# A change to a kernel

A Trainium2 kernel in raw Bass. Each change is traced through the code before it is run; then its result is given, and at the end why.

## The inputs

From the reference program:

~~~python
kernel_name = 'mk_metaformer_d2_conv_nchw256_r4_a5b920'
~~~

The reference program's inputs, by name, type and shape:

~~~text
x: float32 [16, 64, 56, 56]
L0_conv_w_l: float32 [1, 16, 3, 3, 3]
L0_conv_b_l: float32 [1]
L0_conv_w_r: float32 [1, 16, 3, 3, 3]
L0_conv_b_r: float32 [1]
L0_ffn_Wg: float32 [64, 8]
L0_ffn_bg: float32 [8]
L0_ffn_W1: float32 [8, 64, 256]
L0_ffn_b1: float32 [8, 256]
L0_ffn_W2: float32 [8, 256, 64]
L0_ffn_b2: float32 [8, 64]
L1_conv_weights: float32 [36864, 1]
L1_conv_real_scaling_factor: float32 [1, 64, 1, 1]
L1_ffn_Wr: float32 [64, 8]
L1_ffn_br: float32 [8]
L1_ffn_W1: float32 [8, 64, 128]
L1_ffn_b1: float32 [8, 128]
L1_ffn_W2: float32 [8, 128, 64]
L1_ffn_b2: float32 [8, 64]
L1_ffn_gamma: float32 [64]
L1_ffn_beta: float32 [64]
~~~

## The kernel

This version passes the check below. Parts that the changes do not touch are left out, as marked.

~~~python
from contextlib import ExitStack
import concourse.bass as bass
from concourse import mybir
F32 = mybir.dt.float32
F32R = mybir.dt.float32r
BF16 = mybir.dt.bfloat16
I32 = mybir.dt.int32
ALU = mybir.AluOpType
ACT = mybir.ActivationFunctionType
AX = mybir.AxisListType
P = 128
T, C, HH, WW = 16, 64, 56, 56
PIX = HH * WW
NP = T // 2
ROWS = 8
KT = HH // ROWS
NT = NP * KT
TW = ROWS * WW
SUB = 4
GW = TW // SUB
HALF = 16
# ... lines 22 to 29 left out
ST = 32
DT = NT - ST
CHUNK = 8
NCH = ST // CHUNK
CG = CHUNK * SUB * 2
NPR = E * (E - 1) // 2
BT = 256
NB = -(-((ST * TW * 2 + NPR * (BT - 1)) // BT) // 4) * 4
ROWW = C + 2
SUBW = 2 * ROWW + 2 * E
PWC = H0 + 2 * CH0 * C + 2 * CH0 + 1
ZF = NB * BT * ROWW // P // NT
# ... lines 42 to 44 left out
def build(nc, A, out):
    top = ExitStack()
    semaphores = []
    def sem(ctx, name):
        s = ctx.enter_context(nc.semaphore(name))
        semaphores.append(s)
        return s
    def sbuf(ctx, name, shape, dt=F32):
        return ctx.enter_context(nc.sbuf_tensor(name, shape, dt))
    def psum(ctx, name, shape, dt=F32):
# ... lines 55 to 61 stand in the diff
    WT = dram("scr_wtok", [DT, 2 * E, TW])
    ROWS_OF = dram("scr_rows", [ST, GW, SUB * SUBW])
    XS = dram("scr_sorted", [NB * BT, ROWW])
    YS = dram("scr_sorted_out", [NB * BT, C])
    PID = dram("scr_pair_of_block", [GW, 2], I32)
    XN4 = dram("scr_xn4", [NT, P, TW])
    IDX = dram("scr_idx", [NP, 4], I32)
    WSEL = dram("scr_wsel", [NP, 4])
# ... lines 70 to 74 left out
    def tile(x, n):
        return x[:, bass.ds(n, 1), :].rearrange("p o w -> p (o w)")
    def exists(n):
        return not isinstance(n, int) or 0 <= n < NT
    def rows(ap):
        return ap.rearrange("p (r w) -> p r w", w=WW)
    def wait(engine, s, value):
        if not isinstance(value, int) or value > 0:
            engine.wait_ge(s, value)
# ... lines 84 to 87 left out
    def every_tile(engine, step, unit, lag):
        for i in units(engine, NT // unit):
            for m in range(unit):
                step(unit * i + m, m)
        for m in range(lag):
            step(NT + m, m)
    class Norm:
        def __init__(self, ctx, tag, nx, nv, depth=2, group=0, xc=None, split=None):
# ... lines 96 to 99 left out
            if split:
                self.sq_hi = sbuf(ctx, tag + "_sq_hi", [P, depth, TW], F32R)
                self.sq_lo = sbuf(ctx, tag + "_sq_lo", [P, depth, TW], F32R)
                self.squared_hi, self.squared_lo = sem(ctx, tag + "_squared_hi"), sem(ctx, tag + "_squared_lo")
# ... lines 104 to 108 left out
            self.centred, self.squared, self.var_ready, self.seeded = (
                sem(ctx, tag + s) for s in ("_centred", "_squared", "_var_ready", "_seeded"))
            self.seed_squared, self.q_done, self.g_done, self.normed = (
                sem(ctx, tag + s) for s in ("_seed_squared", "_q_done", "_g_done", "_normed"))
# ... lines 113 to 118 left out
        def pe_centre(self, pe, n, m, x):
            b = self.at(m, self.nx)
            wait(pe, self.normed, self.freed(n, m, self.nx))
# ... lines 122 to 170 left out
        def dve_scale(self, dve, n, m, dst, accum=None, half_gamma=-0.5):
            dve.wait_ge(self.g_done, n + 1)
            xc, g = self.xc[:, self.at(m, self.nx), 0:TW], self.g[:, self.at(m, self.depth)]
            dve.scalar_tensor_tensor(out=dst, in0=xc, scalar=half_gamma, in1=g, op0=ALU.mult, op1=ALU.mult,
                                     accum_out=accum).then_inc(self.normed, 1)
        def dve_norm(self, dve, n, m, eps, dst, accum=None):
            self.dve_newton(dve, n, m, eps)
            self.dve_scale(dve, n, m, dst, accum)
    with top:
        moe0 = ExitStack()
        gates = ExitStack()
        pb = [sbuf(gates, f"gate_rows{h}", [4 * GM, HH + 2, WW]) for h in range(2)]
# ... lines 183 to 188 stand in the diff
            SW = TW // 4
            gw = sbuf(ctx, "gate_w", [P, 3, GS])
            xn = sbuf(ctx, "xn1", [P, 4, TW])
            gp = sbuf(ctx, "gate_part", [P, 2, 4, SW])
            gps = psum(ctx, "gate_psum", [P, 2, 512])
            ln = Norm(ctx, "ln1", 4, 2)
            zero = sbuf(ctx, "zero", [P, ZF])
            zero_set, cleared = sem(ctx, "p1_zero"), sem(ctx, "p1_cleared")
            consts, eps_set, x_in, added = (sem(ctx, "p1_" + s) for s in ("consts", "eps", "x", "added"))
            part_ready, part_copied = sem(ctx, "p1_part"), sem(ctx, "p1_part_copied")
            xn_stored = [sem(ctx, f"p1_xn_stored{b}") for b in range(4)]
            gp_stored = [sem(ctx, f"p1_gp_stored{b}") for b in range(2)]
            with nc.Block() as block:
                @block.sync
                def _(sp):
# ... lines 204 to 226 stand in the diff
                    sp.dma_start(gw[:], A["gate_w"]).then_inc(consts, 16)
# ... lines 228 to 242 stand in the diff
                        h, jj = divmod(j, 4)
                        sp.dma_start(pb[h][GM * jj:GM * (jj + 1), 1:HH + 1, :].rearrange("p (x r) w -> p x (r w)", r=2),
                                     GPART[KT * j:KT * (j + 1)].rearrange("k (q g) w -> g (k q) w", g=GS)[0:GM])\
                            .then_inc(loaded, 16)
                    sp.wait_ge(cleared, 16 * NT)
                    for b in range(4):
                        sp.wait_ge(xn_stored[b], 32 * NT // 4)
                    for b in range(2):
                        sp.wait_ge(gp_stored[b], 16 * NT // 8)
                @block.tensor
                def _(pe):
                    pe.wait_ge(consts, 48)
                    def gate(n, m):
                        pe.wait_ge(ln.normed, n + 1)
                        wait(pe, part_copied, n - 1)
                        for tap in (1, 0, 2):
                            to, fro = slice(max(0, 1 - tap), WW - max(0, tap - 1)), slice(max(0, tap - 1), WW - max(0, 1 - tap))
                            for q in range(4):
                                o = rows(gps[GS * q:GS * (q + 1), m % 2, 0:SW])
                                src = rows(xn[:, m % 4, SW * q:SW * (q + 1)])
                                mm = pe.matmul(o[:, :, to], gw[:, tap, :], src[:, :, fro], start=(tap == 1), stop=(tap == 2))
                        mm.then_inc(part_ready, 1)
                    def step(n, m):
                        if exists(n):
                            if isinstance(n, int):
                                pe.wait_ge(x_in, 16 if n == 0 else 32)
                            elif m == 0:
                                pe.wait_ge(x_in, 2 * n + 32)
                            ln.pe_centre(pe, n, m, tile(X, n))
                        if exists(n - 1):
                            ln.pe_var(pe, n - 1, m - 1)
                        if exists(n - 3):
                            gate(n - 3, m - 3)
                    every_tile(pe, step, UNIT, 3)
                @block.scalar
                def _(act):
                    act.wait_ge(eps_set, 2)
                    def copy_part(n, m):
                        act.wait_ge(part_ready, n + 1)
                        if m % 4 == 0:
                            wait(act, gp_stored[m // 4], 2 * (n - m))
                        act.activation(gp[:, m // 4, m % 4], gps[:, m % 2, 0:SW], ACT.Copy).then_inc(part_copied, 1)
                    def step(n, m):
                        if exists(n):
                            ln.act_square(act, n, m)
                        if exists(n - 1):
                            ln.act_seed(act, n - 1, m - 1, 0)
                        if exists(n - 4):
                            copy_part(n - 4, (m - 4) % UNIT)
                    every_tile(act, step, UNIT, 4)
                @block.vector
                def _(dve):
                    dve.memset(EPS[:, 0:1], EPS_C).then_inc(eps_set, 1)
                    dve.memset(EPS[:, 1:2], EPS_T).then_inc(eps_set, 1)
                    def step(n, m):
                        ln.dve_newton(dve, n, m, EPS_C)
                        wait(dve, xn_stored[m % 4], 8 * (n - m % 4))
                        wait(dve, part_ready, n - 3)
                        wait(dve, added, n - 3)
                        ln.dve_scale(dve, n, m, xn[:, m % 4])
                    every_tile(dve, step, UNIT, 0)
                @block.gpsimd
                def _(pool):
                    pool.memset(zero[:], 0.0).then_inc(zero_set, 1)
                    def step(n, m):
                        pool.wait_ge(ln.normed, n + 1)
                        x = tile(X, n)
                        pool.tensor_tensor(x, x, xn[:, m % 4], ALU.add).then_inc(added, 1)
# ... lines 311 to 330 stand in the diff
                            sp.dma_start(Z[KT:KT + NT].rearrange("(f h k) c w -> h k c f w", h=2, k=KT)[h, k],
                                         z[C * h:C * h + C, :, k, :]).then_inc(stored, 16)
                        sp.dma_start(Z[k], pair_rows(NP - 1)[:, k]).then_inc(stored, 16)
                        sp.dma_start(Z[KT + NT + k], pair_rows(0)[:, k]).then_inc(stored, 16)
                    sp.wait_ge(stored, 16 * 4 * KT)
                @block.gpsimd
                def _(pool):
                    pool.memset(gt[:], 0.0).then_inc(zeroed, 1)
                @block.vector
                def _(dve):
# ... lines 341 to 347 stand in the diff
                            dve.tensor_tensor(z[:, f, k], bps[:, f, 0:TW], z[:, f, k], ALU.mult).then_inc(gated, 1)
                @block.tensor
                def _(pe):
                    pe.wait_ge(loaded, 16 * (4 + NP))
                    pe.wait_ge(zeroed, 5)
                    def gate_sum(k):
# ... lines 354 to 362 left out
                    for k in range(KT):
# ... lines 364 to 366 left out
                        for f in range(4):
                            if k >= 1:
                                pe.wait_ge(gated, 4 * (k - 1) + f + 1)
                            pe.matmul(bps[:, f, 0:TW], gbc[:, f, :], gt[:, k % 2], start=True, stop=True).then_inc(spread, 1)
                @block.scalar
                def _(act):
                    act.wait_ge(zeroed, 5)
                    act.wait_ge(loaded, 16 * (4 + NP))
# ... lines 375 to 379 left out
        gates.close()
        LG = sbuf(moe0, "logits", [GW, DT * SUB * 2, E])
        pos = sbuf(moe0, "position", [GW, ST * SUB * 2], I32)
        pw = sbuf(moe0, "pair_weights", [GW, ST * SUB * 2, 2])
        hs = sbuf(moe0, "hidden", [P, 2 * CH0, 2, TW])
        onehot = hs[0:GW].rearrange("p k a w -> p (k a w)").bitcast(BF16)\
            .rearrange("p (c j g) -> p c j g", c=NCH, j=NPR)
        rank = sbuf(moe0, "rank", [GW, NCH, CG])
        ends = sbuf(moe0, "scan_ends", [GW, NCH, NPR])
        gaps = sbuf(moe0, "pair_gap", [GW, NCH * CG])
        lower = sbuf(moe0, "first_is_lower", [GW, NCH * CG])
        move = sbuf(moe0, "moved_rows", [GW, 2, 2, SUB * SUBW])
        sent, fixed = sem(moe0, "p4s_sent"), sem(moe0, "p4s_fixed")
        rows_in = [sem(moe0, f"p4s_rows{b}") for b in range(2)]
        NJ = ST // 2
        EARLY = 2
        def fetch(pool, j):
# ... lines 397 to 403 stand in the diff
                at = ROWW * im + C
                pool.tensor_copy(rows_[:, :, at:at + 2],
                                 pw[:, 16 * j:16 * j + 16, :].rearrange("p (q i) v -> p q i v", i=2)[:, :, im])\
# ... lines 407 to 412 stand in the diff
        with ExitStack() as ctx:
            win = sbuf(ctx, "shifted_and_own", [P, 2, 4, TW])
            sel = sbuf(ctx, "shift_sel", [P, P])
            rg = sbuf(ctx, "rows_gate", [P, SUBW])
            bg = sbuf(ctx, "b_gate", [GW, SUB * 2, E])
            code_of = sbuf(ctx, "pair_code", [GW, NPR])
            xn = sbuf(ctx, "xn2", [P, 4, TW])
            raw = sbuf(ctx, "rows", [GW, 2, SUB, SUBW])
            lgs = sbuf(ctx, "sparse_logits", [GW, 2, CG, E])
# ... lines 422 to 446 left out
            ln = Norm(ctx, "ln2", 3, 2)
            consts, prepared, shifted, added, rows_ready, raw_done, lg_done, rank_done = (
                sem(ctx, "p3_" + s) for s in ("consts", "prepared", "shifted", "added", "rows_ready", "raw", "lg_done", "rank"))
            place_done, counted, thp_done, pid_out = (sem(ctx, "p3_" + s) for s in ("place", "counted", "tanh", "pid"))
            z_in = [sem(ctx, f"p3_z{b}") for b in range(2)]
            xn_stored = [sem(ctx, f"p3_xn_stored{b}") for b in range(4)]
            raw_stored = [sem(ctx, f"p3_raw_stored{b}") for b in range(2)]
# ... lines 454 to 463 left out
            with nc.Block() as block:
                @block.sync
                def _(sp):
                    def load(n, b):
                        def gated(tile_of, a, c0, c1):
                            return Z[tile_of:tile_of + 4, 2 * HALF * a + c0:2 * HALF * a + c1].rearrange("k c w -> c k w")
                        left, right = (0, HALF), (HALF, 2 * HALF)
                        sp.dma_start(win[C:P, b], Z[n + KT:n + KT + 4].rearrange("k c w -> c k w")).then_inc(z_in[b], 16)
                        sp.dma_start(win[0:HALF, b], gated(n + KT, 1, *left)).then_inc(z_in[b], 16)
                        sp.dma_start(win[HALF:2 * HALF, b], gated(n, 1, *right)).then_inc(z_in[b], 16)
                        sp.dma_start(win[2 * HALF:3 * HALF, b], gated(n + 2 * KT, 0, *left)).then_inc(z_in[b], 16)
                        sp.dma_start(win[3 * HALF:C, b], gated(n + KT, 0, *right)).then_inc(z_in[b], 16)
                    sp.dma_start(sel[:], A["shift_sel"]).then_inc(consts, 16)
                    sp.dma_start(rg[:], A["rows_gate"]).then_inc(consts, 16)
                    sp.dma_start(bg[:].rearrange("p s e -> p (s e)"), A["b_gate"].partition_broadcast(GW))\
                        .then_inc(consts, 16)
# ... lines 480 to 489 stand in the diff
                        if 0 <= n - 6 < ST:
                            sp.wait_ge(raw_done, 2 * (n - 6) + 2)
                            sp.dma_start(ROWS_OF[n - 6], raw[:, n % 2].rearrange("p s w -> p (s w)"))\
                                .then_inc(raw_stored[n % 2], 16)
                    for b in range(4):
                        sp.wait_ge(xn_stored[b], 16 * DT // 4)
                    for b in range(2):
                        sp.wait_ge(raw_stored[b], 16 * ST // 2)
                    sp.wait_ge(place_done, PLACE_STEPS)
                    sp.dma_start(PID, pidi[:]).then_inc(pid_out, 16)
                    sp.wait_ge(pid_out, 16)
                @block.gpsimd
                def _(pool):
# ... lines 503 to 515 stand in the diff
                    def shift(n):
                        if n % 4 == 0:
                            pe.wait_ge(z_in[n // 4 % 2], 80 * (n // 8 + 1))
                        pe.matmul(dps[:, 0:TW], sel[:], win[:, n // 4 % 2, n % 4], start=True, stop=True).then_inc(shifted, 1)
                    def count_rows():
                        pe.wait_ge(place_done, COUNT_STEPS)
# ... lines 522 to 529 left out
                    def rows_of(n):
                        pe.wait_ge(ln.normed, n + 1)
                        for h in range(2):
                            wait(pe, raw_done, 2 * n + h - 1)
                            for s in range(2):
                                cols = slice(GW * (2 * h + s), GW * (2 * h + s) + GW)
                                if n < ST:
                                    mm = pe.matmul(rows_half(h)[:, s], xn[:, n % 4, cols], rg[:], start=True, stop=True)
                                else:
                                    mm = pe.matmul(rows_half(h)[:, s, 2 * ROWW:], xn[:, n % 4, cols], rg[:, 2 * ROWW:],
# ... lines 540 to 542 left out
                    for n in range(NT + 4):
                        if 0 <= n - 2 < NT:
                            ln.pe_var(pe, n - 2, n - 2)
                        if n < NT:
                            pe.wait_ge(added, n + 1)
                            ln.pe_centre(pe, n, n, tile(X, n))
# ... lines 549 to 555 left out
                def _(act):
                    def copy_rows(n):
                        wait(act, lg_done, n - 1)
                        wait(act, raw_stored[n % 2], 16 * (min(n, ST) // 2))
                        for h in range(2):
                            act.wait_ge(rows_ready, 2 * n + h + 1)
                            if n < ST:
                                act.activation(raw[:, n % 2, 2 * h:2 * h + 2], rows_half(h), ACT.Copy).then_inc(raw_done, 1)
                            else:
                                act.activation(raw[:, n % 2, 2 * h:2 * h + 2, 2 * ROWW:], rows_half(h)[:, :, 2 * ROWW:],
                                               ACT.Copy).then_inc(raw_done, 1)
                    for n in range(NT + 5):
                        if 0 <= n - 1 < NT:
                            ln.act_square(act, n - 1, n - 1)
                        if 0 <= n - 2 < NT:
                            ln.act_seed(act, n - 2, n - 2, 1)
# ... lines 572 to 577 left out
                def _(dve):
# ... lines 579 to 583 left out
                    def keep_logits(n):
                        dve.wait_ge(raw_done, 2 * n + 2)
                        if n < ST:
                            k = n % CHUNK * SUB * 2
                            to = lgs[:, n // CHUNK % 2, k:k + SUB * 2, :]
                        else:
                            to = LG[:, (n - ST) * SUB * 2:(n - ST + 1) * SUB * 2, :]
                        dve.tensor_tensor(to.rearrange("p (s i) e -> p s (i e)", i=2), raw[:, n % 2, :, 2 * ROWW:],
                                          bg[:].rearrange("p (s i) e -> p s (i e)", i=2), ALU.add).then_inc(lg_done, 1)
                    def norm(n):
                        ln.dve_newton(dve, n, n, EPS_T)
                        wait(dve, rows_ready, 2 * (n - 3))
                        if n - 4 >= ST:
                            dve.wait_ge(xn_stored[n % 4], 16 * ((n - ST) // 4))
                        ln.dve_scale(dve, n, n, xn[:, n % 4])
# ... lines 599 to 644 left out
                    def place_step(s):
# ... lines 646 to 649 left out
                        c, t = divmod(s - BASED, 3)
                        k, v = divmod(s - PLACED, 2)
# ... lines 652 to 706 left out
                    for n in range(NT + 6):
                        if n < NT:
                            x = tile(X, n)
                            dve.wait_ge(shifted, n + 1)
                            dve.tensor_tensor(x, x, dps[:, 0:TW], ALU.add).then_inc(added, 1)
# ... lines 712 to 715 left out
                        c, k = divmod(n - CHUNK - 6, CHUNK)
# ... lines 717 to 723 left out
        G = 2 * SUB * 2
        w1 = sbuf(moe0, "w1", [P, E * H0])
        w2 = sbuf(moe0, "w2", [P, E, CH0, C])
        b1 = sbuf(moe0, "b1", [P, E, CH0])
        b2 = sbuf(moe0, "b2", [P, E])
        S = sbuf(moe0, "tokens", [P, 2, TW])
        WB = sbuf(moe0, "w_bc", [P, 2, E, TW])
        countdown = sbuf(moe0, "countdown", [GW, G, E])
        key = sbuf(moe0, "key", [GW, G, E])
        chosen = sbuf(moe0, "chosen", [GW, 2, G, E])
        rest = sbuf(moe0, "rest", [GW, G, E])
        best = sbuf(moe0, "best", [GW, 2, G])
        first = sbuf(moe0, "first", [GW, G])
        gap = sbuf(moe0, "gap", [GW, G])
        th = sbuf(moe0, "th", [GW, G])
        w12 = sbuf(moe0, "w12", [GW, 2, G])
        ident = sbuf(moe0, "ident", [P, P])
        wst = sbuf(moe0, "w_stage", [GW, 2, SUB, 32])
        wtt = sbuf(moe0, "w_strips", [P, 2, GW])
        wps = psum(moe0, "w_psum", [P, 2, 512])
        consts, prepared, top2_done, tanh_done, transposed, copied = (
            sem(moe0, "p4_" + s) for s in ("consts", "prepared", "top2", "tanh", "transposed", "copied"))
        tok_in = [sem(moe0, f"p4_tok{b}") for b in range(2)]
        wb_in = [sem(moe0, f"p4_wb{b}") for b in range(2)]
        wt_stored = [sem(moe0, f"p4_wt_stored{b}") for b in range(2)]
# ... lines 749 to 755 left out
        def load_tokens(sp, n, b):
            sp.dma_start(S[:, b], XN2[bass.ds(n, 1)].rearrange("o p w -> (o p) w")).then_inc(tok_in[b], 16)
        def load_weights(sp, n, b):
            for a in range(2):
                sp.dma_start(WB[C * a:C * a + C, b], WT[bass.ds(n, 1), E * a:E * a + E]
                             .rearrange("o e w -> (o e) w").partition_broadcast(C)).then_inc(wb_in[b], 16)
        def store_weights(sp, u):
            for b in range(2):
                sp.wait_ge(copied, 2 * u + b + 1)
                for s in range(SUB):
                    sp.dma_start(WT[bass.ds(2 * u + b, 1), :, GW * s:GW * (s + 1)]
# ... lines 767 to 777 left out
        def copy_weights(act, u):
            for b in range(2):
                act.wait_ge(transposed, 2 * u + 2)
                wait(act, wt_stored[b], 16 * SUB * u)
# ... lines 782 to 786 left out
        def top2_step(dve, u, s):
            L = LG[:, bass.ds(u * G, G), :]
# ... lines 789 to 819 left out
        with ExitStack() as ctx:
            pr = sbuf(ctx, "weighted", [P, 2, TW])
            wpb = sbuf(ctx, "block_weights", [P, 4, PWC])
            tkb = sbuf(ctx, "block_rows", [P, 4, 2, ROWW])
# ... lines 824 to 831 left out
            up_done, gelu_done, down_done, weighted, summed = (
                sem(ctx, "p4_" + s) for s in ("up", "gelu", "down", "weighted", "summed"))
            pid_in, turned, turned_in = (sem(ctx, "p4s_" + s) for s in ("pid", "turned", "turned_added"))
            turn, share_done, xs_done, b_up, b_gelu, b_down, ys_done, back, part_done, yo_done = (
                sem(ctx, "p4s_" + s) for s in ("turn", "share", "xs", "up", "gelu", "down", "ys", "back", "part", "yo"))
            wp_in = [sem(ctx, f"p4s_w{b}") for b in range(4)]
            tk_in = [sem(ctx, f"p4s_tok{b}") for b in range(4)]
            y_out = [sem(ctx, f"p4s_y{b}") for b in range(2)]
            got = [sem(ctx, f"p4s_got{b}") for b in range(4)]
            D1 = NU // 2
            ONE = SUB * SUBW
            flat = move[:].rearrange("p b t w -> p (b t w)")
            def gathered(k):
                return flat[:, (k % 4) * SUB * 2 * C:(k % 4 + 1) * SUB * 2 * C]
# ... lines 846 to 858 left out
            def every_block(engine, step):
                for i in range(2):
                    for m in range(4):
                        step(4 * i + m, m)
                with engine.Fori(2, NB // 4 - 2) as i:
                    for m in range(4):
                        step(4 * i + m, m)
                for m in range(8):
                    step(NB - 8 + m, m % 4)
                step(NB, 0)
            def turned_at(u, k, late):
                g, r = divmod(16 * (u - D1) + k - 3 - late, 3)
                return g if r == 0 and 0 <= g < ST - 1 else None
# ... lines 872 to 881 stand in the diff
                                       yo[:, n % 2].rearrange("p s c -> p (s c)")).then_inc(y_out[n % 2], 16)
                    for b in range(2):
                        pool.wait_ge(y_out[b], 16 * NB // 2)
                    for k in range(ST):
                        wait(pool, turned, k - 3)
                        for g in range(SUB * 2):
                            i = SUB * 2 * k + g
                            pool.indirect_dma_start(gathered(k)[:, C * g:C * g + C], None, YS,
                                                    bass.IndirectOffsetOnAxis(pos[:, i:i + 1], 0)).then_inc(got[k % 4], 16)
                @block.sync
                def _(sp):
                    def refill(u, b):
                        n = 2 * u + b
                        sp.wait_ge(wt_stored[b], 16 * SUB * (u + 2))
# ... lines 896 to 899 left out
                    def load_rows(n, b):
                        sp.dma_start(tkb[:, b].rearrange("p s w -> p (s w)"),
                                     XS.rearrange("(n p s) c -> n p (s c)", p=P, s=2)[bass.ds(n, 1)]
                                     .rearrange("o p w -> (o p) w")).then_inc(tk_in[b], 16)
                    def load_block(n, b):
                        pair = sp.value_load(pidr[0:1, bass.ds(n, 1)], min_val=0, max_val=NPR - 1)
                        sp.dma_start(wpb[:, b], A["pair_w"][bass.ds(pair, 1)].rearrange("o p w -> (o p) w"))\
                            .then_inc(wp_in[b], 16)
                    def step(n, m):
                        if isinstance(n, int) and n == NB:
                            return
                        if not isinstance(n, int) or n + 5 < NB:
                            sp.wait_ge(share_done, n + 2)
                            sp.wait_ge(turn, n + 2)
                            load_rows(n + 5, (m + 1) % 4)
                        if in_blocks(n + 3):
                            wait(sp, ys_done, n)
                            load_block(n + 3, (m + 3) % 4)
# ... lines 918 to 926 left out
                    for b in range(2):
                        sp.wait_ge(wt_stored[b], 16 * SUB)
                        load_weights(sp, b, b)
                    for u in units(sp, D1 - 1):
                        store_weights(sp, u + 1)
                        for b in range(2):
                            refill(u, b)
                    store_weights(sp, D1)
                    refill(D1 - 1, 0)
                    sp.wait_ge(pid_in, 16)
                    sp.wait_ge(sent, 16 * ST * SUB * 2)
                    for n in range(3):
                        load_rows(n, n)
                        load_block(n, n)
                    load_rows(3, 3)
                    refill(D1 - 1, 1)
                    sp.wait_ge(share_done, 1)
                    sp.wait_ge(turn, 1)
                    load_rows(4, 0)
                    every_block(sp, step)
# ... lines 947 to 951 left out
                def _(pe):
# ... lines 953 to 974 left out
                    def turn_back(g):
                        pe.wait_ge(got[g % 4], 16 * SUB * 2 * (g // 4 + 1))
                        wait(pe, turned_in, g)
                        for s in range(SUB):
# ... lines 979 to 981 left out
                    def body(u, ahead=True, last=False):
                        for k in range(2 * E):
# ... lines 984 to 989 left out
                            elif ahead:
# ... lines 991 to 1026 left out
                    def step(n, m):
                        if in_blocks(n + 2):
                            tokens_wait(n + 2, m + 2)
                        for c in range(CH0):
                            if in_blocks(n + 1):
                                block_up(n + 1, m + 1, c)
                        if in_blocks(n + 2):
                            turn_tokens(n + 2, m + 2)
                        for c in range(CH0):
                            if in_blocks(n):
                                block_down(n, m, c)
                        if in_blocks(n - 1):
                            turn_out(n - 1, (m - 1) % 4)
# ... lines 1040 to 1044 left out
                    body(D1 - 1, ahead=False)
# ... lines 1046 to 1053 left out
                    every_block(pe, step)
# ... lines 1055 to 1057 left out
                    turn_back(ST - 1)
                @block.scalar
                def _(act):
                    def body(u, top2=True, ahead=True):
                        for k in range(4 * E):
                            e, c = divmod(k % SN, CH0)
# ... lines 1064 to 1067 left out
                            if k == 2 * CH0 + 1 and ahead:
# ... lines 1069 to 1082 left out
                    def step(n, m):
                        if in_blocks(n - 1):
                            block_out(n - 1, (m - 1) % 4)
                        for c in range(CH0):
                            if in_blocks(n + 1):
                                block_gelu(n + 1, m + 1, c)
# ... lines 1089 to 1095 left out
                    every_block(act, step)
# ... lines 1097 to 1099 left out
                def _(dve):
# ... lines 1101 to 1104 left out
                    def body(u, top2=True):
                        for k in range(2 * E):
                            b, e = divmod(k, E)
                            n = 2 * u + b
                            x = tile(X, ST + n)
# ... lines 1110 to 1141 left out
                    def step(n, m):
                        if in_blocks(n + 2):
                            keep_tokens(n + 2, m + 2)
                        if in_blocks(n - 1):
                            weigh_rows(n - 1, (m - 1) % 4)
# ... lines 1147 to 1157 left out
                    every_block(dve, step)
                    for u in range(D1, NU):
                        body(u, u + 2 < NU)
                    add_back(ST - 1)
        moe0.close()
        with ExitStack() as ctx:
# ... lines 1164 to 1174 left out
            consts, signed, zeroed, pad_hi_done, pad_lo_done, conv_done, x3_done = (
                sem(ctx, "p5_" + s) for s in ("consts", "signed", "zeroed", "pad_hi", "pad_lo", "conv", "x3"))
            average_ready = sem(ctx, "p5_average")
            stored = [sem(ctx, f"p5_stored{b}") for b in range(2)]
# ... lines 1179 to 1183 left out
            def every_step(engine, step):
                for i in units(engine, NP // 2 - 1):
                    for m in range(V):
                        step(V * i + m, m)
                for m in range(V):
                    step(NT - V + m, m)
            with nc.Block() as block:
                @block.sync
                def _(sp):
# ... lines 1193 to 1195 left out
                    def store(n, m):
                        sp.wait_ge(ln4.normed, n + 1)
                        sp.dma_start(XN4[bass.ds(n, 1)].rearrange("o p w -> (o p) w"), xn4[:, m % 2])\
# ... lines 1199 to 1203 left out
                def _(pe):
                    pe.wait_ge(average_ready, 1)
                    def conv(n, m):
                        pair, k = divmod(m, KT)
# ... lines 1208 to 1210 left out
                        for t9 in range(9):
                            dy, dx = divmod(t9, 3)
# ... lines 1213 to 1219 left out
                    def step(n, m):
                        if exists(n + LEAD):
                            ln3.pe_centre(pe, n + LEAD, m + LEAD, tile(X, n + LEAD))
                        conv(n, m)
                        if exists(n - 2):
                            ln4.pe_var(pe, n - 2, m)
                        if exists(n - 1):
                            centre4(n - 1, m + 1)
                        if exists(n + LEAD):
                            ln3.pe_var(pe, n + LEAD, m + LEAD)
# ... lines 1230 to 1236 left out
                    every_step(pe, step)
# ... lines 1238 to 1241 left out
                def _(act):
                    act.activation(AVGR[:], AVG[:], ACT.Copy).then_inc(average_ready, 1)
                    def step(n, m):
                        if exists(n + LEAD):
                            ln3.act_square(act, n + LEAD, m + LEAD)
                        if exists(n - 2):
                            ln4.act_seed(act, n - 2, m, 1)
                        if exists(n - 1):
                            ln4.act_square(act, n - 1, m + 1)
                        if exists(n + LEAD):
                            ln3.act_seed(act, n + LEAD, m + LEAD, 0)
# ... lines 1253 to 1259 left out
                    every_step(act, step)
# ... lines 1261 to 1264 left out
                def _(dve):
                    for border in borders(pad_hi):
                        dve.memset(border, 0.0).then_inc(zeroed, 1)
                    def norm3(n, m):
                        pair, k = divmod(m, KT)
                        wait(dve, pad_lo_done, n - 1)
                        ln3.dve_norm(dve, n, m, EPS_C, xn3[:, m % 2])
                        dve.wait_ge(ln3.normed, n + 1)
# ... lines 1273 to 1276 left out
                    def norm4(n, m):
                        wait(dve, stored[m % 2], past_stores(n, m))
                        ln4.dve_norm(dve, n, m, EPS_T, xn4[:, m % 2], accum=MSUM[:, bass.ds(n, 1)])
                    def past_stores(n, m):
                        return 8 * (n - m % 2)
                    def step(n, m):
                        if exists(n - 1) and exists(n + LEAD - 1):
                            norm3(n + LEAD - 1, (m + LEAD - 1) % V)
                        dve.wait_ge(conv_done, n + 1)
                        x = tile(X, n)
                        dve.scalar_tensor_tensor(out=x, in0=cps[:, m % 2, 0:TW], scalar=sf[:, 0:1], in1=x,
                                                 op0=ALU.mult, op1=ALU.add).then_inc(x3_done, 1)
                        if exists(n - 2):
                            norm4(n - 2, m)
# ... lines 1291 to 1293 left out
                    every_step(dve, step)
# ... lines 1295 to 1297 left out
                def _(pool):
                    for border in borders(pad_lo):
                        pool.memset(border, 0.0).then_inc(zeroed, 1)
                    def lo3(n, m):
                        pair, k = divmod(m, KT)
# ... lines 1303 to 1308 left out
                    def step(n, m):
                        if exists(n + LEAD):
                            ln3.pool_square_lo(pool, n + LEAD, m + LEAD)
                        if exists(n - 1) and exists(n + LEAD - 1):
                            lo3(n + LEAD - 1, (m + LEAD - 1) % V)
                        if exists(n - 1):
                            ln4.pool_square_lo(pool, n - 1, m + 1)
# ... lines 1316 to 1318 left out
                    every_step(pool, step)
                    ln4.pool_square_lo(pool, NT - 1, 1)
        with ExitStack() as ctx:
            wr = sbuf(ctx, "w_route", [P, E])
            br = sbuf(ctx, "b_route", [NP, 2, E])
            ones = sbuf(ctx, "ones8", [NP, NP])
            ms = sbuf(ctx, "mean", [P, NP])
            ms2 = sbuf(ctx, "mean_scaled", [P, NP])
            names = ("lg", "shift", "ex", "rw", "rs", "ex2", "rank", "beats", "tmp", "iota")
            t3 = {n: sbuf(ctx, "r_" + n, [NP, 2, E]) for n in names}
            mx, sm, ri = (sbuf(ctx, "r_" + n, [NP, 2]) for n in ("mx", "sm", "ri"))
            loads, scale = sbuf(ctx, "r_loads", [NP, E]), sbuf(ctx, "r_scale", [NP, E])
            pick = sbuf(ctx, "r_pick", [NP, 2, 2])
            pidx = sbuf(ctx, "r_pidx", [NP, 2, 2])
            pidi = sbuf(ctx, "r_pidi", [NP, 2, 2], I32)
            dd, ee, wse = (sbuf(ctx, "r_" + n, [NP, 2]) for n in ("dd", "ee", "wse"))
            wsel = sbuf(ctx, "r_wsel", [NP, 2, 2])
            lp = [psum(ctx, f"r_lg{a}", [NP, 512]) for a in range(2)]
            ldp = psum(ctx, "r_ldp", [NP, 512])
            consts, s_v, s_mm, s_a, s_out = (sem(ctx, "p6_" + s) for s in ("consts", "v", "mm", "a", "out"))
# ... lines 1339 to 1425 left out
        with ExitStack() as ctx:
# ... lines 1427 to 1451 left out
            (consts, idx_in, w2_sum, w2_mean, w2_done, b2_mm, b2_a, b2_done, up_done, gelu_done, down_done, u_done,
             squared, var_done, seeded, q_done, q2_done, g_done, normed, scaled, out_done) = (
                sem(ctx, "p7_" + s) for s in (
                    "consts", "idx", "w2sum", "w2mean", "w2", "b2mm", "b2a", "b2", "up", "gelu", "down", "u",
                    "squared", "var", "seeded", "q", "q2", "g", "normed", "scaled", "out"))
            w_in = [sem(ctx, f"p7_w{b}") for b in range(2)]
            tok_in = [[sem(ctx, f"p7_tok{b}_{k}") for k in range(KT)] for b in range(2)]
            stored = [sem(ctx, f"p7_stored{b}") for b in range(2)]
# ... lines 1460 to 1471 left out
            with nc.Block() as block:
                @block.sync
                def _(sp):
                    sp.dma_start(idr[:], IDX.rearrange("(o j) s -> o (j s)", o=1)).then_inc(idx_in, 16)
                    def load_weights(p, b):
                        for q in range(4):
# ... lines 1478 to 1485 left out
                            sp.dma_start(b2r[C * a:C * a + C, b, s:s + 1],
                                         A["b2_l1"][bass.ds(e, 1)].rearrange("o c u -> (o c) u")).then_inc(w_in[b], 16)
# ... lines 1488 to 1495 left out
                    def pair(p, b, last):
# ... lines 1497 to 1501 left out
                        for k in range(KT):
                            if not last:
                                if exists(p - 1):
                                    sp.wait_ge(normed, KT * (p - 1) + k + 1)
# ... lines 1506 to 1612 left out
                def _(dve):
# ... lines 1614 to 1643 left out
                    def finish(p, b, k):
                        n, v = KT * p + k, (KT * b + k) % 2
                        dve.wait_ge(g_done, n + 1)
                        dve.scalar_tensor_tensor(out=nrm[:, v], in0=u[:, b, k], scalar=hgam[:, 0:1], in1=g[:, v],
                                                 op0=ALU.mult, op1=ALU.mult).then_inc(normed, 1)
                        dve.wait_ge(normed, n + 1)
# ... lines 1650 to 1682 left out
        for im in range(2):
# ... lines 1684 to 1703 left out
    for im in range(2):
# ... lines 1705 to 1707 left out
    for im in range(2):
# ... lines 1709 to 1712 left out
    for im in range(2):
# ... lines 1714 to 1754 left out
~~~

## The check

Each version is built for the chip and then run in the instruction-level simulator with its race detector on. The run must end, and the outputs must be finite and agree with the reference within bounds. A version can fail by a data race, a semaphore race, a deadlock, NaN or inf, wrong values, a read of memory that it has not written, or a refusal by the build. The simulator fills memory that was never written with NaN and refuses most reads of bytes that still belong to an earlier tile.

## Change 1, to the kernel above

~~~diff
--- before.py
+++ after.py
@@ -55,7 +55,6 @@
         return ctx.enter_context(nc.psum_tensor(name, shape, dt))
     def dram(name, shape, dt=F32):
         return nc.dram_tensor(name, shape, dt).ap()
-    XLR = dram("scr_xlr", [NT, 4 * HALF, TW])
     GPART = dram("scr_gate_part", [NT, P, TW // 4])
     Z = dram("scr_gated", [NT + 2 * KT, 4 * HALF, TW])
     XN2 = dram("scr_xn2", [DT, P, TW])
@@ -183,6 +182,7 @@
         gs = sbuf(gates, "gate_sel", [4 * GM, 2, 3, 2 * T])
         gb = sbuf(gates, "gate_bias", [2 * T, 1])
         gbc = sbuf(gates, "gate_bc", [P, 4, P])
+        z = sbuf(gates, "gated", [P, 4, KT, TW])
         loaded = sem(gates, "gates_loaded")
         with ExitStack() as ctx:
             UNIT = 8
@@ -204,23 +204,25 @@
                     def load(n, tiles):
                         sp.dma_start(X[:, bass.ds(n, tiles), :], A["x"][bass.ds(n, tiles)].rearrange("k p w -> p k w"))\
                             .then_inc(x_in, 16)
-                    def step(n, m):
-                        if exists(n):
-                            sp.dma_start(XS.rearrange("(p q) c -> p (q c)", p=P)[:, bass.ds(n * ZF, ZF)], zero[:])\
+                    def step(n):
+                        if n < NT:
+                            sp.dma_start(XS.rearrange("(p q) c -> p (q c)", p=P)[:, ZF * n:ZF * (n + 1)], zero[:])\
                                 .then_inc(cleared, 16)
-                        if m == 0 and exists(n) and exists(n - UNIT):
+                        if n % UNIT == 0 and UNIT <= n < NT:
                             sp.wait_ge(x_in, 2 * n + 16)
                             load(n, UNIT)
-                        if exists(n - UNIT):
-                            sp.wait_ge(ln.normed, n - UNIT + 1)
+                        d = n - UNIT
+                        if d >= 0:
+                            j, k = divmod(d, KT)
+                            sp.wait_ge(ln.normed, d + 1)
                             for a in range(2):
-                                sp.dma_start(XLR[bass.ds(n - UNIT, 1), 2 * HALF * a:2 * HALF * (a + 1)]
-                                             .rearrange("o c w -> (o c) w"),
-                                             xn[C * a:C * a + 2 * HALF, m % 4]).then_inc(xn_stored[m % 4], 16)
-                        if m % 4 == 3 and exists(n - UNIT):
-                            sp.wait_ge(part_copied, n - UNIT + 1)
-                            sp.dma_start(GPART[bass.ds(n - UNIT - 3, 4)].rearrange("n p w -> p n w"), gp[:, m // 4])\
-                                .then_inc(gp_stored[m // 4], 16)
+                                to = C * (j % 2) + 2 * HALF * a
+                                sp.dma_start(z[to:to + 2 * HALF, j // 2, k], xn[C * a:C * a + 2 * HALF, d % 4])\
+                                    .then_inc(xn_stored[d % 4], 16)
+                            if d % 4 == 3:
+                                sp.wait_ge(part_copied, d + 1)
+                                sp.dma_start(GPART[d - 3:d + 1].rearrange("n p w -> p n w"), gp[:, d // 4 % 2])\
+                                    .then_inc(gp_stored[d // 4 % 2], 16)
                     sp.dma_start(CEN[:], A["centre"]).then_inc(consts, 16)
                     load(0, 1)
                     sp.dma_start(AVG[:], A["average"]).then_inc(consts, 16)
@@ -228,15 +230,16 @@
                     sp.wait_ge(x_in, 16)
                     load(1, UNIT - 1)
                     sp.wait_ge(zero_set, 1)
-                    every_tile(sp, step, UNIT, 0)
+                    for n in range(NT):
+                        step(n)
                     sp.dma_start(gs[:], A["gate_sel"]).then_inc(loaded, 16)
                     sp.dma_start(gbc[:], A["gate_bc"]).then_inc(loaded, 16)
                     sp.dma_start(gb[0:T, :], A["b_l"].partition_broadcast(T)).then_inc(loaded, 16)
                     sp.dma_start(gb[T:2 * T, :], A["b_r"].partition_broadcast(T)).then_inc(loaded, 16)
                     for j in range(NP):
                         if j == NP - 2:
-                            for m in range(UNIT):
-                                step(NT + m, m)
+                            for n in range(NT, NT + UNIT):
+                                step(n)
                         groups = KT * (j + 1) // 4 + 1 if j < NP - 2 else NT // 4
                         for b in range(2):
                             sp.wait_ge(gp_stored[b], 16 * ((groups + 1 - b) // 2))
@@ -311,20 +314,15 @@
                     every_tile(pool, step, UNIT, 0)
         with ExitStack() as ctx:
             gt = sbuf(ctx, "gates", [P, 2, TW])
-            z = sbuf(ctx, "gated", [P, 4, KT, TW])
             gps = psum(ctx, "gate_sum", [2 * T, 2, 512])
             bps = psum(ctx, "gate_bc_psum", [P, 4, 512])
             zeroed, summed, tanhed, spread, gated, stored = (
                 sem(ctx, "p2_" + s) for s in ("zeroed", "summed", "tanhed", "spread", "gated", "stored"))
-            z_in = sem(ctx, "p2_z_in")
             with nc.Block() as block:
                 def pair_rows(j):
                     return z[C * (j % 2):C * (j % 2) + C, j // 2]
                 @block.sync
                 def _(sp):
-                    for j in range(NP):
-                        sp.dma_start(pair_rows(j), XLR[KT * j:KT * (j + 1)].rearrange("k c w -> c k w"))\
-                            .then_inc(z_in, 16)
                     for k in range(KT):
                         sp.wait_ge(gated, 4 * (k + 1))
                         for h in range(2):
@@ -341,7 +339,6 @@
                     for h in range(2):
                         for r in (0, HH + 1):
                             dve.memset(pb[h][:, r, :], 0.0).then_inc(zeroed, 1)
-                    dve.wait_ge(z_in, 16 * NP)
                     for k in range(KT):
                         for f in range(4):
                             dve.wait_ge(spread, 4 * k + f + 1)
@@ -397,7 +394,7 @@
             wait(pool, sent, 16 * 2 * SUB * 2 * (j - 1))
             pool.dma_start(move[:, j % 2], ROWS_OF[2 * j:2 * j + 2].rearrange("t p w -> p t w"))\
                 .then_inc(rows_in[j % 2], 16)
-        def send(pool, j):
+        def send(pool, j, ahead):
             pool.wait_ge(rows_in[j % 2], 16 * (j // 2 + 1))
             rows_ = move[:, j % 2].rearrange("p t (s w) -> p (t s) w", w=SUBW)
             for im in range(2):
@@ -407,6 +404,8 @@
                     .then_inc(fixed, 1)
             pool.wait_ge(fixed, 2 * j + 2)
             for g in range(16):
+                if g == 8 and j + 1 < NJ:
+                    ahead(j + 1)
                 sub, im = divmod(g, 2)
                 pool.indirect_dma_start(XS, bass.IndirectOffsetOnAxis(pos[:, 16 * j + g:16 * j + g + 1], 0),
                                         rows_[:, sub, ROWW * im:ROWW * im + ROWW], None).then_inc(sent, 16)
@@ -480,10 +479,12 @@
                     sp.dma_start(code_of[:], A["pair_code"].partition_broadcast(GW)).then_inc(consts, 16)
                     sp.dma_start(before[:], A["before"]).then_inc(consts, 16)
                     sp.dma_start(lane[:], A["lane"]).then_inc(consts, 16)
+                    load(0, 0)
                     for n in range(NT + 6):
-                        if n % 4 == 0 and n < NT:
-                            wait(sp, added, n - 4)
-                            load(n, n // 4 % 2)
+                        g = n + 3
+                        if g % 4 == 0 and g < NT:
+                            wait(sp, shifted, g - 4)
+                            load(g, g // 4 % 2)
                         if ST <= n - 5 < NT:
                             sp.wait_ge(ln.normed, n - 4)
                             sp.dma_start(XN2[n - 5 - ST], xn[:, (n - 5) % 4]).then_inc(xn_stored[(n - 5) % 4], 16)
@@ -503,13 +504,13 @@
                     def stored_rows(j):
                         for b in range(2):
                             pool.wait_ge(raw_stored[b], 16 * (j + 1))
-                    stored_rows(0)
-                    fetch(pool, 0)
+                    def fetch_stored(j):
+                        stored_rows(j)
+                        fetch(pool, j)
+                    fetch_stored(0)
                     for j in range(EARLY):
-                        stored_rows(j + 1)
-                        fetch(pool, j + 1)
                         pool.wait_ge(place_done, BASED + 3 * (2 * j // CHUNK) + 3)
-                        send(pool, j)
+                        send(pool, j, fetch_stored)
                 @block.tensor
                 def _(pe):
                     pe.wait_ge(consts, 96)
@@ -872,10 +873,10 @@
             with nc.Block() as block:
                 @block.gpsimd
                 def _(pool):
+                    def fetch_next(j):
+                        fetch(pool, j)
                     for j in range(EARLY, NJ):
-                        if j + 1 < NJ:
-                            fetch(pool, j + 1)
-                        send(pool, j)
+                        send(pool, j, fetch_next)
                     for n in range(NB):
                         pool.wait_ge(yo_done, 2 * n + 2)
                         pool.dma_start(YS.rearrange("(n p s) c -> n p (s c)", p=P, s=2)[n],
~~~

### Trace

1. The diff, in order:
 - `XLR` (DRAM scratch) is removed.
 - `z` [P, 4, KT, TW] moves from the second phase's `ctx` to `gates`, so it is live in phase 1.
 - Phase 1 `sp.step` is unrolled with plain integers. Its stores go from `xn` to `z` instead of to `XLR`; `gp` slots become `d // 4 % 2`. Semaphores that its DMAs raise: `cleared`, `x_in`, `xn_stored`, `gp_stored`.
 - The calls of `step` become `range(NT)` and `range(NT, NT + UNIT)`.
 - Phase 2 loses the load of `z`, the semaphore `z_in` and the vector wait on it.
 - `send` gains `ahead`, called at `g == 8`. It touches `move`, `sent` and `rows_in`.
 - The phase 3 loads of `win` come three iterations earlier and wait on `shifted`, not `added`.
 - Phase 3 and phase 4 pool: the fetch of j+1 moves from before `send(j)` to its middle.

2. Space in phase 1. TW = 448, so one tile is 1792 bytes per partition. `X` has 56 tiles: 100352. `z`: 28 x 1792 = 50176. `pb`: 2 x 58 x 56 x 4 = 25984. `xn` 7168, `gp` 2 x 4 x 112 x 4 = 3584, `gbc` 2048, `gs` 768. `onehot` fits `hs` with E = 8, so NB = 140, ZF = 330 and `zero` is 1320. `gw` is 384 with GS = 32. Sum: 191784, plus `gb` 4. The constants CEN and AVG at 128 columns add 1024, and EPS and MSUM 232: 193044. `Norm.xc` is written by TensorE, which writes PSUM only, so it costs no SBUF. The remaining Norm buffers have depth 2, 3584 bytes each; five would give 210964, against about 208 KiB. Their declarations are left out, so the total is not exact, but the printed lines show no overflow.

3. Does each row of `z` get the bytes that it had before? Before: `pair_rows(j)` = `z[64*(j%2) : +64, j//2]` took tiles 7j..7j+6 in `XLR`, whose rows 32a..32a+31 came from `xn[64a : 64a+32]`. Now d = 0 gives j 0, k 0, rows 0 and 32. d = 27 gives j 3, k 6, rows 64 and 96, slot 1. d = 55 gives j 7, k 6, rows 64 and 96, slot 3. Every partition and slot is written once, by SBUF to SBUF copies of float32 with partitions in dim 0. Mapping equal.

4. Phase 1 counts. Each tile adds 32 to `xn_stored[d % 4]`. The vector engine at n = 4 waits for `8 * 4` = 32, tile 0's two stores. The final `32 * NT // 4` = 448 is 14 tiles x 32. Tile n+4 cannot be stored before its slot is rewritten, so no later store fills the count. `gp`: d = 3 stores slot 0 from tiles 0..3, d = 7 slot 1, as before. `x_in`: n = 8 waits for 32, what tiles 0 and 1..7 gave; n = 48 waits for 112, the total of seven loads. These close.

5. `xn_stored` is waited in full by sync at the end of block 1, while `z` is next read by the vector engine in block 2, with `z_in` gone. Is that ordered? Block 2's pool does `pool.memset(gt[:], 0.0)` with no wait. `gt` now lies where phase 1's `ctx` buffers were, and those were read by other engines, so both rest on the joining of engines between the Blocks. Sync reaches that join only after `sp.wait_ge(xn_stored[b], 32 * NT // 4)`. Nothing in the printed lines lets vector pass it earlier.

6. `win` in phase 3. `load(0, 0)` comes first. At n = 1, g = 4: wait 0, slot 1. At n = 5, g = 8: `wait(sp, shifted, 4)`, slot 0, whose tiles 0..3 are exactly the first four matmuls. At n = 49, g = 52: wait 48, slot 1 held tiles 44..47. The only printed reader of `win` is `pe.matmul(dps..., win[:, n // 4 % 2, n % 4]...)`, and its own completion raises `shifted`. The PE passed `z_in[0]` >= 80 before shifting tile 0, so the second load's 80 cannot meet the first wait. Highest Z row: 52 + 14 + 4 = 70 = NT + 2 KT.

7. Can sync's earlier wait close a cycle? At iteration n it waits for the shift of tile n-2. By then it has stored `xn` up to tile n-6 and raw rows up to n-7, which permits norms up to n-2 and `copy_rows` up to n-5. The PE's exact order of `shift` and `rows_of` is in left-out lines 549 to 555. The loop bounds (NT + 4, `pe_var(n - 2)`) put `rows_of` about four tiles behind, within that allowance. No cycle is shown.

8. `send` and `fetch`. `fetch(j)` begins `wait(pool, sent, 16 * 2 * SUB * 2 * (j - 1))`, that is 256 (j - 1), then writes `move[:, j % 2]`. `send(j)` issues 16 indirect DMAs, each `.then_inc(sent, 16)`: 256 per send, reading `move[:, j % 2]`.
 Before the change, fetch(2) ran before send(1): issued total 256, wait 256. Only all sixteen DMAs of send(0) could meet it.
 Now:
 - Send(0), g = 8: `ahead(1)` waits for 0, so it is skipped; it writes slot 1, which is fresh. Harmless.
 - Send(1): waits `rows_in[1]` >= 16, makes two copies, waits `fixed` >= 4, issues g = 0..7 (+128 possible), then `ahead(2)` waits `sent` >= 256. Issued total is 256 + 128 = 384.

9. Does anything force send(0)'s sixteen DMAs to finish before send(1)'s first eight are issued? The waits between are `rows_in[1]` (a fetch that waited on no `sent`), `fixed`, and `place_done`, which the vector engine raises. None depends on `sent`. The Trainium skill's DMA page says a DMA's 16 engines post their +1 independently, that two DMAs in flight sharing one semaphore can meet a wait meant for the earlier one, and that one queue does not order completion. So `sent` >= 256 can be met by, say, 255 from send(0) and 1 from send(1).

10. What follows: `pool.dma_start(move[:, 0], ROWS_OF[4:6])` may be issued while a late scatter of send(0) still reads those rows. A data race may stand behind the ambiguous wait. It repeats later in phase 4: send(3) calls fetch(4) waiting for 768 with 768 + 128 issued. At the last, j = 15, the guard `j + 1 < NJ` stops it.

11. Could this count style be harmless elsewhere in the code? The waits with numbers above either cover all that was issued or use one semaphore per slot: `x_in` is drained before the next load, `z_in`, `raw_stored`, `got` are split by slot, and `sync` waits `sent` for `16 * ST * SUB * 2` = 4096, the full total. The wait in `fetch` is the one that became partial.

12. Remaining: `fetch_stored(j + 1)` waits `raw_stored` >= 16 (j + 2), which sync supplies unconditionally, so no deadlock. `rows_in[0]` for fetch(2) rises from 16 to 32 after send(0) passed its 16.

13. Weighing: the move of `z` and the earlier `win` loads close. The fault is `wait(pool, sent, 256 * j)` in the middle of `send(j)`, first met at j = 1 in phase 3. Different increments can satisfy it, whatever the timing; an overwrite of `move` may stand behind it. The forecast is a semaphore race on `sent`, with a data race on `move` as the second reading.

Verdict before the run: it fails with a semaphore race (chance of passing: 10 in 100).

### Result

The version failed with a semaphore race.

~~~text
SemaphoreRace: Pool (I-1801) waits for semaphore $129 p4s_sent >= 256, which can be met by Pool (I-1747) (incremented it to 144), Pool (I-1750) (incremented it to 160), Pool (I-1753) (incremented it to 176), Pool (I-1756) (incremented it to 192), Pool (I-1759) (incremented it to 208), Pool (I-1762) (incremented it to 224), Pool (I-1765) (incremented it to 240), Pool (I-1768) (incremented it to 256) and also by Pool (I-1776) (incremented it to 272), Pool (I-1779) (incremented it to 288), Pool (I-1782) (incremented it to 304), Pool (I-1785) (incremented it to 320), Pool (I-1788) (incremented it to 336), Pool (I-1791) (incremented it to 352), Pool (I-1794) (incremented it to 368), Pool (I-1797) (incremented it to 384): on hardware the wait may pass after either.
~~~

## Trying a fix

Steps 8 and 9 found it: `p4s_sent` >= 256 is the wait of `fetch(2)` inside send(1); increments to 144..256 belong to send(0), those to 272..384 to send(1). A repair must count each `move` slot alone, so `sent` is split by `j % 2`, sync's total included.

~~~diff
--- before.py
+++ after.py
@@ -387,10 +387,11 @@
         lower = sbuf(moe0, "first_is_lower", [GW, NCH * CG])
         move = sbuf(moe0, "moved_rows", [GW, 2, 2, SUB * SUBW])
-        sent, fixed = sem(moe0, "p4s_sent"), sem(moe0, "p4s_fixed")
+        sent = [sem(moe0, f"p4s_sent{b}") for b in range(2)]
+        fixed = sem(moe0, "p4s_fixed")
         rows_in = [sem(moe0, f"p4s_rows{b}") for b in range(2)]
         NJ = ST // 2
         EARLY = 2
         def fetch(pool, j):
-            wait(pool, sent, 16 * 2 * SUB * 2 * (j - 1))
+            wait(pool, sent[j % 2], 16 * 2 * SUB * 2 * (j // 2))
             pool.dma_start(move[:, j % 2], ROWS_OF[2 * j:2 * j + 2].rearrange("t p w -> p t w"))\
                 .then_inc(rows_in[j % 2], 16)
@@ -409,5 +410,5 @@
                 sub, im = divmod(g, 2)
                 pool.indirect_dma_start(XS, bass.IndirectOffsetOnAxis(pos[:, 16 * j + g:16 * j + g + 1], 0),
-                                        rows_[:, sub, ROWW * im:ROWW * im + ROWW], None).then_inc(sent, 16)
+                                        rows_[:, sub, ROWW * im:ROWW * im + ROWW], None).then_inc(sent[j % 2], 16)
         with ExitStack() as ctx:
             win = sbuf(ctx, "shifted_and_own", [P, 2, 4, TW])
@@ -936,5 +937,6 @@
                     refill(D1 - 1, 0)
                     sp.wait_ge(pid_in, 16)
-                    sp.wait_ge(sent, 16 * ST * SUB * 2)
+                    for b in range(2):
+                        sp.wait_ge(sent[b], 16 * ST * SUB)
                     for n in range(3):
                         load_rows(n, n)
~~~

When `fetch(j)` waits for 256 * (j // 2) on its slot, exactly j // 2 sends have been issued there, so every one must land before `move[:, j % 2]` is overwritten. Eight sends per slot give 2048, which sync awaits on both. One more semaphore is needed. The risks are a left-out use of `sent` and a second fault in the `z` or `win` changes that the first one hid; a pass is likely. Chance of passing: 82 in 100.

The patched version passed the check.

The run confirms that the split `sent` closes the race and that neither risk in the forecast, a left-out use of `sent` or a fault in the `z` or `win` changes, stops this check; the patched version was not run on a chip. It is a cure: `fetch` stays in the middle of `send`, no overlap is given up, and one more semaphore is used. The forecast's "must" is too strong: a `fetch` put back ahead of the first scatter of `send` would also make its wait count all that was issued, but it would take back that part of the change.

## Why change 1 failed

The rule is in the message and in the Trainium skill's DMA page: two DMAs in flight on one semaphore can meet a wait meant for the earlier one. Before the change `fetch(2)` came ahead of `send(1)`, so the same wait line asked for everything issued.

Harm on a chip, `fetch(2)` overwriting `move[:, 0]` while a scatter of `send(0)` still reads it, is not shown (not run). Within one ring the later write comes after the earlier read, but nothing orders the two across engines, over which their packets may be spread.

The trace in hindsight. Steps 8 and 9 decided it and hold. Step 12 is false in "which sync supplies unconditionally": each store first waits `raw_done` >= 2 * (n - 6) + 2; its finding of no deadlock is not affected. Step 6 is false in "Highest Z row": 70 is the end of the slice, so the last row read is 69, and the load stays inside `Z` as the step found. Step 2 guessed `GS` and the `Norm` buffers, step 5 the joining of engines between Blocks, and step 7 the left-out tensor order. The patched version keeps the moved `z`, the removed `z_in` and the earlier `win` loads, which settles the findings of those three for the check. The data race on `move` named in step 10 is absent there, since its `fetch` waits for every scatter issued on that slot.

To carry over. When a wait or a DMA on a shared semaphore moves, compare the awaited count with everything issued by the time of the wait. An increment beyond the count is safe if it is ordered after the wait or after the increments that the wait counts. If it is ordered after neither, the wait no longer names the earlier DMAs: await all that was issued, order the later DMAs, or give each slot its own semaphore.
